# A change to a kernel

A Trainium2 kernel in raw Bass. Each change is traced through the code before it is run; then its result is given, and at the end why.

## The inputs

From the reference program:

~~~python
kernel_name = 'mk_cond_resid_d4_seqx_r4_0da226'
~~~

The reference program's inputs, by name, type and shape:

~~~text
x: float32 [2, 1024, 256]
cond_64: float32 [2, 64]
fside_16xSxS_0: float32 [16, 1024, 1024]
mask_BxS_bf1: bool [2, 1024]
mask_BxS_bk0: bool [2, 1024]
L0_cond_g_norm: float32 [256]
L0_cond_Wq: float32 [256, 1024]
L0_cond_Wkv: float32 [256, 128]
L0_cond_q_scale: float32 [64]
L0_cond_k_scale: float32 [64]
L0_cond_null_attn_bias: float32 [16]
L0_cond_w0: float32 [1, 256]
L0_cond_b0: float32 [256]
L0_cond_g0: float32 [256]
L0_cond_w1: float32 [256, 256]
L0_cond_b1: float32 [256]
L0_cond_g1: float32 [256]
L0_cond_w2: float32 [256, 16]
L0_cond_b2: float32 [16]
L0_cond_Wout: float32 [1024, 256]
L0_cond_g_out: float32 [256]
L1_cond_g_in: float32 [256]
L1_cond_null_attn_bias: float32 [16]
L1_cond_Wq: float32 [256, 1024]
L1_cond_Wkv: float32 [256, 128]
L1_cond_Wo: float32 [1024, 256]
L1_cond_g_out: float32 [256]
L2_cond_wt: float32 [8, 256]
L2_cond_wg: float32 [8, 64]
L2_cond_w_gate: float32 [8, 256, 128]
L2_cond_w_up: float32 [8, 256, 128]
L2_cond_w_down: float32 [8, 128, 256]
L2_cond_sw_gate: float32 [256, 256]
L2_cond_sw_up: float32 [256, 256]
L2_cond_sw_down: float32 [256, 256]
L3_cond_wt: float32 [8, 256]
L3_cond_wg: float32 [8, 64]
L3_cond_w_gate: float32 [8, 256, 128]
L3_cond_w_up: float32 [8, 256, 128]
L3_cond_w_down: float32 [8, 128, 256]
L3_cond_sw_gate: float32 [256, 256]
L3_cond_sw_up: float32 [256, 256]
L3_cond_sw_down: float32 [256, 256]
~~~

## The kernel

This version passes the check below. Parts that the changes do not touch are left out, as marked.

~~~python
import concourse.bass as bass
from concourse import mybir
from contextlib import ExitStack
F32 = mybir.dt.float32
F16 = mybir.dt.float16
I32 = mybir.dt.int32
U8 = mybir.dt.uint8
ALU = mybir.AluOpType
ACT = mybir.ActivationFunctionType
AX = mybir.AxisListType.X
P = 128
B, S, D = 2, 1024, 256
H, DH = 16, 64
INNER = H * DH
TILES = S // P
KC = D // P
HU = 4
HG = H // HU
UNITS = HG * B
STEPS = 2 * TILES
UW = HU * DH
E, M = 8, 128
SM = 256
G = 64
CHUNK = 4
CHUNKS = B * TILES // CHUNK
EB = E + SM // M
WS = 256.0
BIG = 60000.0
NEG = -1.0e30
EPS = 1e-5
TAB = S + P
class Plan:
    def __init__(self):
        self.steps = STEPS * UNITS * HU
        self.groups = []
        self.first_group = []
        for n in range(self.steps):
            self.first_group.append(len(self.groups))
            nk = self.tile(n) + 1
            for j in range(0, nk, 4):
                self.groups.append((n, j, min(4, nk - j)))
        self.first_group.append(len(self.groups))
    def tile(self, n):
        return (n // (UNITS * HU)) % TILES
    def layer(self, n):
        return n // (UNITS * HU * TILES)
    def unit(self, n):
        return n // HU
    def of(self, n):
        return range(self.first_group[n], self.first_group[n + 1])
    def at(self, n):
        return list(self.of(n)) if 0 <= n < self.steps else []
    def groups_done(self, n):
        return self.first_group[n + 1]
def model(nc, a, out):
    plan = Plan()
    N = plan.steps
    ctx = ExitStack()
    with ctx:
        def sb(name, shape, dt=F32):
            return ctx.enter_context(nc.sbuf_tensor(name, shape, dt))
        def pb(name, shape):
            return ctx.enter_context(nc.psum_tensor(name, shape, F32))
        def sem(name):
            return ctx.enter_context(nc.semaphore(name))
        table = nc.dram_tensor("rel_table", (H, P, TAB + P), F32).ap()
# ... lines 68 to 106 left out
        ot_hi = sb("ot_hi", [P, UW], F16)
        ot_lo = sb("ot_lo", [P, UW], F16)
# ... lines 109 to 163 left out
        def moe_view(layer, hl, off, n):
            base = 2 * off_base[off]
            size = off_size[off]
            return moe_h[layer][:, base + hl * size: base + hl * size + n]
        sizes = {"gate": 2048, "up": 2048, "down": 2048, "sgate": 512, "sup": 512, "sdown": 512}
        off_base, off_size, at = {}, {}, 0
        for name, size in sizes.items():
            off_base[name], off_size[name] = at, size
            at += size
        sc = [pb(f"sc{i}", [P, S]) for i in range(2)]
        tp = [pb(f"tp{i}", [P, 512]) for i in range(2)]
        op = pb("op", [P, 512])
        aux = pb("aux", [P, 512])
        def free_banks(n):
            return 0 <= n < N - 4 and all(plan.tile(i) < TILES // 2 for i in range(n + 1, n + 4))
        def banks(n):
            if free_banks(n):
                return aux, sc[n // 2 % 2][:, 512:1024]
            return aux, aux
        def sems(part, names):
            return {name: sem(part + "_" + name) for name in names.split()}
        setup = sems("setup", """mhalf ident rel kn0 place ones penalty big pad nss nrinv nkd nt nka nkb
                    mt mtd cb lg lgh stats rstd z tanh h pt t mm tab""")
        s = sems("attn", """scores bias biased probs
                    pt p_hi p_lo pv
                    q_proj q_ss q_r q_nd q_na q_t q_hi q_lo q_dup q_null null
                    x_st x_rs xn xt xt_hi xt_lo kv kv_act kv_r kv_d kv_v k_dup kt k_hi k_lo
                    d_null p_null denom r_den o_null o_raw o_n ot ot_hi ot_lo y y_s y_acc
                    y_st y_rs y_n x_new""")
        f = sems("moe", """xt xt_hi xt_lo logit shifted exp comb gu tenth leaky h h_hi h_lo down y out""")
        job_done = sem("job_done")
# ... lines 195 to 200 left out
        def bcast(ap, n):
            return bass.AP(ap.tensor, ap.offset, [[0, P], [1, n]])
        def flat(t):
            names_ = {3: "p a b -> p (a b)", 4: "p a b c -> p (a b c)"}
            return t.rearrange(names_[len(t.shape)]) if len(t.shape) > 2 else t
        jobs = []
        for i, pre in ((0, "L0_cond_"), (1, "L1_cond_")):
# ... lines 208 to 215 left out
            def ends(name):
                return moe_view(i, 0, name, sizes[name]), moe_view(i, 1, name, sizes[name])
# ... lines 218 to 228 left out
        PIECE = 256
        pieces = []
        job_end = []
# ... lines 232 to 244 left out
        def kv_acts(T):
            return 5 * min(T + 1, TILES) + 3 * max(0, T + 1 - TILES)
        def load_at(jn):
            return 4 * (jn - 3) + 1 + (TILES * HG // 2 if jn >= 6 else 0)
        def y_adds(u):
            T, at_ = divmod(u, UNITS)
            return T * (UNITS - B) + max(0, at_ - B + 1)
        def load_job(eng, jn):
            if jn >= 2:
                eng.wait_ge(job_done, job_end[jn - 2])
            for src, at_, (c, n_) in jobs[jn][0]:
                eng.dma_start(stage[:, jn % 2, at_:at_ + c * n_].rearrange("p (c n) -> p c n", c=c),
                              src).then_inc(s_stage[jn % 2], 16)
# ... lines 258 to 272 left out
        HEAD_LOADS = 13
        NU = N // HU
        U0 = NU // 2
        STEP_N = UNITS * HU
        FIRST, LAST = -20, N + 8
        TABLE_AT = {-20: 3, -18: 4, -16: 5, -14: 6, -12: 7, -8: 8}
# ... lines 279 to 308 left out
        def _(pool):
            gp = nc.gpsimd
            chain = [0]
            def link(ins):
                chain[0] += 1
                ins.then_inc(pool_chain, 1)
                pool.wait_ge(pool_chain, chain[0])
# ... lines 316 to 326 left out
            def rel_rstd(r):
                pool.wait_ge(setup["stats"], r + 1)
                link(gp.tensor_scalar(r_rs[:, :], r_mv[:, :, 1], EPS, 0.0, ALU.add, ALU.add))
                gp.tensor_tensor(r_rs[:, :], r_rs[:, :], mhalf[:, 0:TILES], ALU.pow).then_inc(setup["rstd"], 1)
# ... lines 331 to 340 left out
            def piece(n):
                jn, hi, lo, at_, w, gain, gc = pieces[n]
                pool.wait_ge(s_stage[jn % 2], stage_value[jn])
                src = stage[:, jn % 2, at_:at_ + w]
                if gain is None:
                    link(gp.tensor_scalar(src, src, WS, 1.0, ALU.mult, ALU.mult))
                else:
                    link(gp.tensor_scalar(src, src, g_in[gain][:, gc:gc + 1], WS, ALU.mult, ALU.mult))
                link(gp.tensor_copy(hi, src))
                gp.tensor_tensor(lo, src, hi, ALU.subtract).then_inc(job_done, 1)
            split = [0]
            def split_to(n):
                while split[0] < n:
                    piece(split[0])
                    split[0] += 1
            pool.wait_ge(s_in["head"], 16 * HEAD_LOADS)
            pool.wait_ge(setup["nss"], 1)
            link(gp.tensor_tensor(null_r[:, :], null_r[:, :], mhalf[:, 0:1], ALU.pow))
            gp.tensor_scalar(null_r[:, :], null_r[:, :], 1e12, 1.0, ALU.min, ALU.mult).then_inc(setup["nrinv"], 1)
            split_to(job_end[0])
            for n in range(FIRST, LAST):
                m, k = divmod(n, HU)
                if TABLE_AT.get(n) == 4:
                    rel_rstd(1)
                if k == 1 and 1 <= m <= NU:
                    u = m - 1
                    pool.wait_ge(s["o_raw"], u + 1)
                    pool.wait_ge(s["r_den"], u + 1)
                    if u >= 1:
                        pool.wait_ge(s["ot"], u)
                    gp.tensor_tensor(o_n[:, :, :], o_raw[:, :, :],
                                     r_den[:, :].unsqueeze(2).to_broadcast([P, HU, DH]), ALU.mult)\
                        .then_inc(s["o_n"], 1)
                if k == 1 and 0 <= m + 3 < U0:
                    u = m + 3
                    pool.wait_ge(s["q_ss"], HU * (u + 1))
                    if u >= 1:
                        pool.wait_ge(s["q_nd"], u)
                    link(gp.tensor_tensor(q_r[:, :], q_ss[:, :], mhalf[:, 0:HU], ALU.pow))
                    link(gp.tensor_scalar(q_r[:, :], q_r[:, :], 1e12 / WS, 1.0, ALU.min, ALU.mult))
# ... lines 381 to 385 left out
                if at_g == 0 and TILES * HG <= g < STEPS * HG:
# ... lines 387 to 389 left out
                    gp.affine_select(out=blk, in_=blk, compare_op=ALU.is_ge, fill=NEG, base=0,
                                     pattern=[[0, HU], [-1, P]], channel_multiplier=1).then_inc(s["bias"], 1)
                if k == 3 and 0 <= m < NU:
                    u = m
                    pool.wait_ge(s["probs"], HU * (u + 1))
                    gp.tensor_tensor(d_null[:, :], neg_max[:, u % 2, :], neg_null[:, u % 2, :], ALU.subtract)\
                        .then_inc(s["d_null"], 1)
                if k == 0 and 2 <= m <= NU + 1 and (m - 2) % UNITS >= B:
                    u = m - 2
                    pool.wait_ge(s["y_s"], u + 1)
# ... lines 400 to 402 left out
                    gp.tensor_tensor(y_t, y_t, y_s[:, :], ALU.add).then_inc(s["y_acc"], 1)
                if k == 0 and 1 <= m <= NU:
                    u = m - 1
                    pool.wait_ge(s["p_null"], u + 1)
# ... lines 407 to 410 left out
                        pool.wait_ge(s["o_raw"], u)
                    gp.tensor_tensor(o_null[:, :, :], null_v[:, :].unsqueeze(1).to_broadcast([P, HU, DH]),
                                     p_null[:, :].unsqueeze(2).to_broadcast([P, HU, DH]), ALU.mult)\
                        .then_inc(s["o_null"], 1)
                for T in range(STEPS):
                    n0 = T * STEP_N
                    if n == n0 - 18:
                        pool.wait_ge(s["x_st"], T + 1)
                        link(gp.tensor_scalar(rstd[:, :], mv[:, :, 1], EPS, 0.0, ALU.add, ALU.add))
                        gp.tensor_tensor(rstd[:, :], rstd[:, :], mhalf[:, 0:B], ALU.pow).then_inc(s["x_rs"], 1)
                    if n == n0 - 12 and T < TILES:
                        pool.wait_ge(s["kv_act"], kv_acts(T))
                        link(gp.tensor_tensor(k_r[:, :], k_ss[:, :], mhalf[:, 0:B], ALU.pow))
                        gp.tensor_scalar(k_r[:, :], k_r[:, :], 1e12 / WS, 1.0, ALU.min, ALU.mult)\
                            .then_inc(s["kv_r"], 1)
                    if n == n0 - 10 and T < TILES:
                        pool.wait_ge(s["kv_d"], T + 1)
                        gp.tensor_copy(k_d[:, :, DH:2 * DH], k_d[:, :, 0:DH]).then_inc(s["k_dup"], 1)
                for p_ in range(STEPS * B):
                    T, bt = divmod(p_, B)
                    mu = T * UNITS + (HG - 1) * B + bt
                    if n == HU * (mu + 2) + 1:
# ... lines 433 to 435 left out
                    if n == HU * (mu + 2) + 3:
                        pool.wait_ge(s["y_n"], p_ + 1)
                        y_t = y_acc[:, bt, :]
                        link(gp.tensor_tensor(y_t, y_t, g_out[T // TILES][:, :], ALU.mult))
                        x_t = x[:, bt * TILES + T % TILES, :]
                        gp.tensor_tensor(x_t, x_t, y_t, ALU.add).then_inc(s["x_new"], 1)
                if n < 0 and split[0] < job_end[2]:
                    split_to(split[0] + 1)
                if k == 2 and job_end[2] <= split[0] < job_end[9] and n >= 2 * HU * load_at(pieces[split[0]][0]):
                    split_to(split[0] + 1)
            split_to(job_end[9])
            pool.wait_ge(s["biased"], N)
            for en in range(2 * CHUNKS * EB):
                if split[0] < len(pieces):
                    split_to(split[0] + 1)
                pool.wait_ge(f["h_hi"], en + 1)
                gp.tensor_tensor(h_lo[:, en % 4, :], h_f[:, en % 2, :], h_hi[:, en % 4, :], ALU.subtract)\
                    .then_inc(f["h_lo"], 1)
        @block.scalar
        def _(act):
# ... lines 456 to 460 left out
            for i, pre in ((0, "L0_cond_"), (1, "L1_cond_")):
                act.dma_start(g_in[i][:, :], a[pre + ("g_norm" if i == 0 else "g_in")].rearrange("(k p) -> p k", p=P),
                              allow_slow_non_contiguous=True).then_inc(s_in["head"], 16)
                act.dma_start(g_out[i][:, :], bcast(a[pre + "g_out"], D)).then_inc(s_in["head"], 16)
# ... lines 465 to 476 left out
            def table_stage(p_):
                r, part = divmod(p_, 4)
                if part == 2:
                    act.wait_ge(setup["z"], r + 1)
                    ac.activation(re, rh, ACT.Tanh, scale=0.5).then_inc(setup["tanh"], 1)
                elif part == 3:
                    for kc in range(KC):
                        act.wait_ge(setup["pt"], KC * r + kc + 1)
                        ac.activation(rht[:, kc, :, :].rearrange("p k n -> p (k n)"), sc[kc][:, :], ACT.Copy)\
                            .then_inc(setup["t"], 1)
            table_stage(2)
            act.wait_ge(setup["nt"], 1)
            ac.activation(kn_a[:, :], aux[:, 0:2 * P].rearrange("p (l n) -> p l n", l=2)[:, :, 0], ACT.Copy)\
                .then_inc(setup["nka"], 1)
            for n in range(FIRST, LAST):
# ... lines 492 to 496 left out
                if 0 <= i < N:
                    w = P * (plan.tile(i) + 1)
# ... lines 499 to 501 left out
                        act.wait_ge(s["pt"], plan.groups_done(i - 2))
                    if i % HU == 0 and u >= 2:
                        act.wait_ge(s["denom"], u - 1)
                    ac.activation(probs[:, i % 2, 0:w], biased[:, i % 2, 0:w], ACT.Exp,
                                  bias=neg_max[:, u % 2, i % HU:i % HU + 1], scale=-1.0,
                                  accum_out=rows[:, u % 2, i % HU:i % HU + 1]).then_inc(s["probs"], 1)
                if k == 3 and 0 <= m + 2 < NU:
                    u = m + 2
                    act.wait_ge(s["q_t"], u + 1)
                    if u >= 2:
                        act.wait_ge(s["scores"], HU * (u - 1))
                    ac.activation(q_b[0:DH, u % 2, :], first[0:DH, :], ACT.Copy).then_inc(s["q_hi"], 1)
                    act.wait_ge(s["q_hi"], u + 1)
                    ac.activation(q_a[0:DH, u % 2, :], q_b[0:DH, u % 2, :], ACT.Copy).then_inc(s["q_dup"], 1)
                if k == 0 and 1 <= m <= NU:
                    u = m - 1
                    act.wait_ge(s["d_null"], u + 1)
                    if u >= 1:
                        act.wait_ge(s["o_null"], u)
                    ac.activation(p_null[:, :], d_null[:, :], ACT.Exp).then_inc(s["p_null"], 1)
                if k == 1 and 0 <= m + 3 < NU:
                    u = m + 3
                    act.wait_ge(s["q_proj"], u + 1)
                    if u < U0:
                        if u >= 1:
                            act.wait_ge(s["q_nd"], u)
                        for h in range(HU):
                            ac.activation(q_sq[:, h, :], first[:, h * DH:(h + 1) * DH], ACT.Square,
                                          accum_out=q_ss[:, h:h + 1]).then_inc(s["q_ss"], 1)
                    ac.activation(q_n[:, u % 2, :], first[:, 0:UW], ACT.Copy, scale=1.0 if u < U0 else DH ** -0.5 / WS)\
                        .then_inc(s["q_na"], 1)
                def small():
                    for T in range(STEPS):
                        n0 = T * STEP_N
                        layer, t = divmod(T, TILES)
                        if n == n0 - 16:
                            act.wait_ge(s["xt"], T + 1)
                            if T >= 2:
                                act.wait_ge(s["q_proj"], UNITS * (T - 1))
                            ac.activation(xt[:, T % 2, 0, :, :, :].rearrange("p b c n -> p (b c n)"), second[:, :], ACT.Copy)\
                                .then_inc(s["xt_hi"], 1)
                        if n == n0 - 12:
                            act.wait_ge(s["kv"], T + 1)
                            if T >= 1:
                                act.wait_ge(s["kt"], T)
                            kv_ps = second[:, 0:B * 2 * DH].rearrange("p (b n) -> p b n", b=B)
                            if layer == 0:
                                for bt in range(B):
                                    ac.activation(k_sq[:, bt, :], kv_ps[:, bt, 0:DH], ACT.Square,
                                                  accum_out=k_ss[:, bt:bt + 1]).then_inc(s["kv_act"], 1)
                                    ac.activation(k_d[:, bt, 0:DH], kv_ps[:, bt, 0:DH], ACT.Copy).then_inc(s["kv_act"], 1)
                            else:
                                for i_ in range(2):
                                    ac.activation(k_d[:, :, i_ * DH:(i_ + 1) * DH], kv_ps[:, :, 0:DH], ACT.Copy,
                                                  scale=1.0 / WS).then_inc(s["kv_act"], 1)
                            ac.activation(v_s[layer][:, t::TILES, 0, :], kv_ps[:, :, DH:2 * DH], ACT.Copy, scale=1.0 / WS)\
                                .then_inc(s["kv_act"], 1)
                        if n == n0 - 8:
                            act.wait_ge(s["kt"], T + 1)
                            ac.activation(k_a[layer][:, :, t * P:(t + 1) * P],
                                          second[:, 0:B * P].rearrange("p (b n) -> p b n", b=B), ACT.Copy)\
                                .then_inc(s["k_hi"], 1)
                    if k == 2 and 0 <= m - 1 < NU:
                        u = m - 1
                        act.wait_ge(s["ot"], u + 1)
                        ac.activation(ot_hi[:, :], second[:, 0:UW], ACT.Copy).then_inc(s["ot_hi"], 1)
                    if k == 3 and 0 <= m - 1 < NU:
                        u = m - 1
                        act.wait_ge(s["y"], u + 1)
                        if u % UNITS < B:
                            if u >= UNITS:
                                act.wait_ge(s["x_new"], (u // UNITS - 1) * B + u % B + 1)
                            dst = y_acc[:, u % B, :]
                        else:
                            if y_adds(u) >= 2:
                                act.wait_ge(s["y_acc"], y_adds(u) - 1)
                            dst = y_s[:, :]
                        ac.activation(dst, second[:, 0:D], ACT.Copy, scale=1.0 / WS).then_inc(s["y_s"], 1)
# ... lines 580 to 591 left out
            def x_hi(cn):
                for kc, bank in enumerate((op, aux)):
                    act.wait_ge(f["xt"], KC * cn + kc + 1)
                    if cn >= 2 and kc == 0:
                        act.wait_ge(f["gu"], EB * (cn - 1))
                    ac.activation(mx_hi[:, cn % 2, kc, :], bank[:, :], ACT.Copy).then_inc(f["xt_hi"], 1)
            def gate_exp(cn):
                act.wait_ge(f["shifted"], cn + 1)
                ac.activation(gl[1][:, :, :], gl[0][:, :, :], ACT.Exp).then_inc(f["exp"], 1)
            x_hi(0)
            gate_exp(0)
            for en in range(2 * CHUNKS * EB):
                cn, e = divmod(en, EB)
                act.wait_ge(f["gu"], en + 1)
                if en >= 1:
                    act.wait_ge(f["leaky"], en)
                ac.activation(g_t, sc[en % 2][:, 0:512], ACT.Copy, scale=0.01 / WS).then_inc(f["tenth"], 1)
                act.wait_ge(f["h"], en + 1)
                if en >= 4:
# ... lines 611 to 617 left out
        def _(dve):
            ve = nc.vector
            chain = [0]
            def link(ins):
                chain[0] += 1
                ins.then_inc(dve_chain, 1)
                dve.wait_ge(dve_chain, chain[0])
# ... lines 625 to 695 left out
            for n in range(FIRST, LAST):
# ... lines 697 to 709 left out
                if 0 <= i < N:
                    w = P * (plan.tile(i) + 1)
# ... lines 712 to 720 left out
                    if g < TILES * HG:
                        dve.wait_ge(s_bias[g % 2], 16 * (g // 2 + 1))
                    else:
                        dve.wait_ge(s["bias"], g - TILES * HG + 1)
                    ve.tensor_tensor_reduce(out=biased[:, i % 2, 0:w], in0=sc[i % 2][:, 0:w],
                                            in1=bias[:, g % 2, i % HU, 0:w], scale=-1.0,
                                            scalar=neg_null[:, u % 2, i % HU:i % HU + 1],
                                            op0=ALU.add, op1=ALU.min,
                                            accum_out=neg_max[:, u % 2, i % HU:i % HU + 1]).then_inc(s["biased"], 1)
                for T in range(STEPS):
                    n0 = T * STEP_N
                    layer, t = divmod(T, TILES)
                    tiles = [bt * TILES + t for bt in range(B)]
                    if n == n0 - 18:
                        if layer == 1:
                            dve.wait_ge(s["x_new"], B * (T - TILES + 1))
                        for bt in range(B):
                            last = ve.bn_stats(st6[:, bt, :], x[:, tiles[bt], :])
                        link(last)
                        for bt in range(B):
                            last = ve.bn_aggr(mv[:, bt, :], st6[:, bt, :])
                        last.then_inc(s["x_st"], 1)
                    if n == n0 - 17:
                        dve.wait_ge(s["x_rs"], T + 1)
                        for bt in range(B):
                            last = ve.tensor_scalar(xn[:, bt, :], x[:, tiles[bt], :], mv[:, bt, 0:1],
                                                    rstd[:, bt:bt + 1], ALU.subtract, ALU.mult)
                        last.then_inc(s["xn"], 1)
                if k == 3 and 0 <= m + 2 < NU:
                    u = m + 2
                    dve.wait_ge(s["q_hi"], u + 1)
                    ve.tensor_tensor(q_a[DH:P, u % 2, :], first[0:DH, :], q_b[0:DH, u % 2, :], ALU.subtract)\
                        .then_inc(s["q_lo"], 1)
                if k == 0 and 0 <= m + 1 < NU:
                    u = m + 1
                    hg = (u % UNITS) // B
                    dve.wait_ge(s["q_null"], u + 1)
                    if u >= 2:
                        dve.wait_ge(s["d_null"], u - 1)
                    ve.scalar_tensor_tensor(neg_null[:, u % 2, :], first[:, 0:HU], -1.0,
                                            null_b[u // U0][:, hg * HU:(hg + 1) * HU], ALU.mult, ALU.subtract)\
                        .then_inc(s["null"], 1)
                def small():
                    for T in range(STEPS):
                        n0 = T * STEP_N
                        layer, t = divmod(T, TILES)
                        if n == n0 - 16:
                            dve.wait_ge(s["xt_hi"], T + 1)
                            ve.tensor_tensor(xt[:, T % 2, 1, :, :, :].rearrange("p b c n -> p (b c n)"), second[:, :],
                                             xt[:, T % 2, 0, :, :, :].rearrange("p b c n -> p (b c n)"), ALU.subtract)\
                                .then_inc(s["xt_lo"], 1)
                        if n == n0 - 12:
                            dve.wait_ge(s["kv_act"], kv_acts(T))
                            kv_ps = second[:, 0:B * 2 * DH].rearrange("p (b n) -> p b n", b=B)
                            ve.scalar_tensor_tensor(v_s[layer][:, t::TILES, 1, :], kv_ps[:, :, DH:2 * DH], 1.0 / WS,
                                                    v_s[layer][:, t::TILES, 0, :], ALU.mult, ALU.subtract)\
                                .then_inc(s["kv_v"], 1)
                        if n == n0 - 8:
                            dve.wait_ge(s["k_hi"], T + 1)
                            cols = slice(t * P, (t + 1) * P)
                            ve.tensor_tensor(k_b[layer][0:DH, :, cols],
                                             second[0:DH, 0:B * P].rearrange("p (b n) -> p b n", b=B),
                                             k_a[layer][0:DH, :, cols], ALU.subtract).then_inc(s["k_lo"], 1)
                    if k == 2 and 0 <= m - 1 < NU:
                        u = m - 1
                        dve.wait_ge(s["ot_hi"], u + 1)
                        ve.tensor_tensor(ot_lo[:, :], second[:, 0:UW], ot_hi[:, :], ALU.subtract).then_inc(s["ot_lo"], 1)
                now = plan.at(n)
                for j in range(max(1, len(now))):
# ... lines 790 to 792 left out
                        dve.wait_ge(s["p_hi"], gi + 1)
                        ve.tensor_tensor(p_lo[:, gi % 4, 0:nb * P], tp[gi % 2][:, 0:nb * P],
                                         p_hi[:, gi % 4, 0:nb * P], ALU.subtract).then_inc(s["p_lo"], 1)
                    if j == 0:
                        small()
                for T in range(TILES):
                    if n == T * STEP_N - 11:
                        dve.wait_ge(s["kv_r"], T + 1)
                        for bt in range(B):
                            last = ve.scalar_tensor_tensor(k_d[:, bt, 0:DH], k_d[:, bt, 0:DH],
                                                           k_r[:, bt:bt + 1], k_scale[:, :], ALU.mult, ALU.mult)
                        last.then_inc(s["kv_d"], 1)
                for p_ in range(STEPS * B):
# ... lines 806 to 815 left out
            def x_lo(cn):
                for kc, bank in enumerate((op, aux)):
                    dve.wait_ge(f["xt_hi"], KC * cn + kc + 1)
                    ve.tensor_tensor(mx_lo[:, cn % 2, kc, :], bank[:, :], mx_hi[:, cn % 2, kc, :], ALU.subtract)\
                        .then_inc(f["xt_lo"], 1)
            def over_e(t_):
                return t_[:, :].unsqueeze(2).to_broadcast([P, CHUNK, E])
            def gate_shift(cn):
                layer, ch = divmod(cn, CHUNKS)
                bt = ch * CHUNK // TILES
                dve.wait_ge(f["logit"], cn + 1)
                link(ve.scalar_tensor_tensor(gl[2][:, :, :], aux[:, 0:CHUNK * E].rearrange("p (t e) -> p t e", t=CHUNK),
                                             0.5 / WS, lg_half[:, layer, bt, :].unsqueeze(1).to_broadcast([P, CHUNK, E]),
                                             ALU.mult, ALU.add))
                link(ve.reduce_max(gm[0][:, :], gl[2][:, :, :], AX))
                ve.tensor_tensor(gl[0][:, :, :], gl[2][:, :, :], over_e(gm[0]), ALU.subtract).then_inc(f["shifted"], 1)
# ... lines 832 to 892 left out
        def _(pe):
            te = nc.tensor
            def three(out_, l_hi, l_lo, r_hi, r_lo, first, last):
                te.matmul(out_, l_hi, r_hi, start=first, stop=False)
                te.matmul(out_, l_hi, r_lo, start=False, stop=False)
                return te.matmul(out_, l_lo, r_hi, start=False, stop=last)
# ... lines 899 to 917 left out
            def table_stage(p_):
# ... lines 919 to 922 left out
                for kc in range(KC):
                    for k in range(TILES):
                        last = te.transpose(sc[kc][:, k * P:(k + 1) * P], rh[:, k, kc * P:(kc + 1) * P], ident[:, :])
                    last.then_inc(setup["pt"], 1)
                pe.wait_ge(setup["t"], KC * (r + 1))
                if r == 0:
                    pe.wait_ge(s_in["w1"], 16)
                    for k in range(TILES):
                        for kc in range(KC):
                            last = te.matmul(sc[k // 4][:, (k % 4) * D:(k % 4 + 1) * D], rht[:, kc, k, :],
                                             w1_sb[:, kc, :], start=(kc == 0), stop=(kc == KC - 1))
                    last.then_inc(setup["mm"], 1)
                else:
                    pe.wait_ge(s_in["w2"], 2 * 16)
                    for i in range(2):
# ... lines 938 to 941 left out
                        last.then_inc(setup["mm"], 1)
            free = {0: [], 1: [], 2: [(setup["nkb"], 1)]}
            def release(b_):
                for sem_, value in free[b_]:
                    pe.wait_ge(sem_, value)
            def take(second_, *after):
                b_ = slot_n // 2 % 2 if second_ and free_banks(slot_n) else 2
                release(b_)
                free[b_] = after
            def pv(gi):
                n, j0, nb = plan.groups[gi]
                layer, h = plan.layer(n), n % HU
                bt = plan.unit(n) % B
                nk = plan.tile(n) + 1
                u = plan.unit(n)
                if gi == plan.first_group[n] and h == 0 and u >= 1:
                    pe.wait_ge(s["o_raw"], u)
                if gi == plan.first_group[n] and plan.unit(n) % UNITS == 0 and h == 0:
                    pe.wait_ge(s["kv_v"], plan.unit(n) // UNITS + 1)
                pe.wait_ge(s["p_lo"], gi + 1)
                o_h = op[:, h * DH:(h + 1) * DH]
                for jj in range(nb):
                    j = j0 + jj
                    v_hi = v_s[layer][:, bt * TILES + j, 0, :]
                    v_lo = v_s[layer][:, bt * TILES + j, 1, :]
                    cols = slice(jj * P, (jj + 1) * P)
                    last = three(o_h, p_hi[:, gi % 4, cols], p_lo[:, gi % 4, cols], v_hi, v_lo,
                                 j == 0, j == nk - 1)
                last.then_inc(s["pv"], 1)
            for n in range(FIRST, LAST):
# ... lines 972 to 977 left out
                if 0 <= i < N:
                    layer, t, u = plan.layer(i), plan.tile(i), plan.unit(i)
# ... lines 980 to 983 left out
                    if h == 0:
                        pe.wait_ge(s["q_dup"], u + 1)
                        pe.wait_ge(s["q_lo"], u + 1)
                        if u % UNITS == 0:
                            pe.wait_ge(s["k_lo"], u // UNITS + 1)
# ... lines 989 to 995 left out
                    for c0 in range(0, w, 512):
                        cw = min(512, w - c0)
                        o_ = sc[i % 2][:, c0:c0 + cw]
                        te.matmul(o_, q_a[:, u % 2, cols], k_a[layer][:, bt, c0:c0 + cw], start=True, stop=False)
                        last = te.matmul(o_, q_b[:, u % 2, cols], k_b[layer][:, bt, c0:c0 + cw],
                                         start=False, stop=True)
                    last.then_inc(s["scores"], 1)
                if k == 3 and 0 <= m + 2 < NU:
                    u = m + 2
                    take(False, (s["q_lo"], u + 1))
                    pe.wait_ge(s["q_na"], u + 1)
                    if u < U0:
                        pe.wait_ge(s["q_nd"], u + 1)
                    for h in range(HU):
                        last = te.transpose(first[0:DH, h * P:(h + 1) * P], q_n[:, u % 2, h * DH:(h + 1) * DH], ident[:, :])
                    last.then_inc(s["q_t"], 1)
                if k == 0 and 0 <= m + 1 < NU:
                    u = m + 1
                    layer = u // U0
                    take(False, (s["null"], u + 1))
                    pe.wait_ge(s["q_dup"], u + 1)
                    if u == 0:
                        pe.wait_ge(setup["big"], 1)
                    for h in range(HU):
                        cols = slice(h * P, (h + 1) * P)
                        te.matmul(first[:, h:h + 1], q_a[:, u % 2, cols], kn_a[:, layer:layer + 1], start=True, stop=False)
                        last = te.matmul(first[:, h:h + 1], q_b[:, u % 2, cols], kn_b[:, layer:layer + 1],
                                         start=False, stop=True)
                    last.then_inc(s["q_null"], 1)
                if k == 1 and 0 <= m + 3 < NU:
                    u = m + 3
                    layer = u // U0
                    T, hg, bt = u // UNITS, (u % UNITS) // B, u % B
                    take(False, (s["q_na"], u + 1), (s["q_ss"], HU * min(u + 1, U0)))
                    if hg == 0:
                        pe.wait_ge(s["xt_lo"], T + 1)
                        if T % TILES == 0:
                            pe.wait_ge(job_done, job_end[3 * layer + 1])
                    for kc in range(KC):
                        cols = slice(hg * UW, (hg + 1) * UW)
                        last = three(first[:, 0:UW], xt[:, T % 2, 0, bt, kc, :], xt[:, T % 2, 1, bt, kc, :],
                                     wq[layer][:, 0, kc, cols], wq[layer][:, 1, kc, cols],
                                     kc == 0, kc == KC - 1)
                    last.then_inc(s["q_proj"], 1)
                def small():
                    for T in range(STEPS):
                        n0 = T * STEP_N
                        layer, t = divmod(T, TILES)
                        if n == n0 - 16:
                            take(True, (s["xt_lo"], T + 1))
                            pe.wait_ge(s["xn"], T + 1)
                            for bt in range(B):
                                for kc in range(KC):
                                    at_ = (bt * KC + kc) * P
                                    last = te.transpose(second[:, at_:at_ + P], xn[:, bt, kc * P:(kc + 1) * P], ident[:, :])
                            last.then_inc(s["xt"], 1)
                        if n == n0 - 12:
                            take(True, (s["kv_v"], T + 1))
                            pe.wait_ge(s["xt_lo"], T + 1)
                            if t == 0:
                                pe.wait_ge(job_done, job_end[3 * layer])
                            for bt in range(B):
                                for kc in range(KC):
                                    last = three(second[:, bt * 2 * DH:(bt + 1) * 2 * DH],
                                                 xt[:, T % 2, 0, bt, kc, :], xt[:, T % 2, 1, bt, kc, :],
                                                 wkv[layer][:, 0, kc, :], wkv[layer][:, 1, kc, :],
                                                 kc == 0, kc == KC - 1)
                            last.then_inc(s["kv"], 1)
                        if n == n0 - 8:
                            take(True, (s["k_lo"], T + 1))
                            if layer == 0:
                                pe.wait_ge(s["k_dup"], T + 1)
                            for bt in range(B):
                                last = te.transpose(second[:, bt * P:(bt + 1) * P], k_d[:, bt, :], ident[:, :])
                            last.then_inc(s["kt"], 1)
                    if k == 2 and 0 <= m - 1 < NU:
                        u = m - 1
                        take(True, (s["ot_lo"], u + 1))
                        pe.wait_ge(s["o_n"], u + 1)
                        o_f = o_n[:, :, :].rearrange("p h d -> p (h d)")
                        for cc in range(UW // P):
                            last = te.transpose(second[:, cc * P:(cc + 1) * P], o_f[:, cc * P:(cc + 1) * P], ident[:, :])
                        last.then_inc(s["ot"], 1)
                    if k == 3 and 0 <= m - 1 < NU:
                        u = m - 1
                        layer, hg = u // U0, (u % UNITS) // B
                        take(True, (s["y_s"], u + 1))
                        if u % U0 == 0:
                            pe.wait_ge(job_done, job_end[3 * layer + 2])
                        for cc in range(UW // P):
                            rows_ = hg * (UW // P) + cc
                            last = three(second[:, 0:D], ot_hi[:, cc * P:(cc + 1) * P], ot_lo[:, cc * P:(cc + 1) * P],
                                         wo[layer][:, 0, rows_, :], wo[layer][:, 1, rows_, :],
                                         cc == 0, cc == UW // P - 1)
                        last.then_inc(s["y"], 1)
# ... lines 1091 to 1122 left out
            def logits(cn):
                layer = cn // CHUNKS
                pe.wait_ge(f["xt_lo"], KC * (cn + 1))
                for i_ in range(CHUNK):
                    cols = slice(i_ * P, (i_ + 1) * P)
                    for kc in range(KC):
                        last = three(aux[:, i_ * E:(i_ + 1) * E], mx_hi[:, cn % 2, kc, cols], mx_lo[:, cn % 2, kc, cols],
                                     wt_s[:, layer, 0, kc, :], wt_s[:, layer, 1, kc, :], kc == 0, kc == KC - 1)
                last.then_inc(f["logit"], 1)
            def gate_up(en):
# ... lines 1133 to 1136 left out
                if cn % CHUNKS == 0:
                    pe.wait_ge(job_done, job_end[9 + 4 * layer] if e >= E else job_end[7 + 4 * layer])
                for name, at_ in (("gate", 0), ("up", 512)):
                    for kc in range(KC):
# ... lines 1141 to 1149 left out
            def down(en):
# ... lines 1151 to 1153 left out
                if cn % CHUNKS == 0:
                    pe.wait_ge(job_done, job_end[9 + 4 * layer] if e >= E else job_end[8 + 4 * layer])
                name, c0 = ("down", e * D) if e < E else ("sdown", (e - E) * D)
                size = 2048 if e < E else 512
# ... lines 1158 to 1179 left out
def kernel(**inputs):
# ... lines 1181 to 1185 left out
    for name, value in inputs.items():
# ... lines 1187 to 1190 left out
        aps[name] = nc.dram_tensor("in_" + name, v.shape, mybir.dt.from_np(v.dtype), kind="ExternalInput").ap()
    out = nc.dram_tensor("out", (B, S, D), F32, kind="ExternalOutput").ap()
# ... lines 1193 to 1195 left out
~~~

## The check

Each version is built for the chip and then run in the instruction-level simulator with its race detector on. The run must end, and the outputs must be finite and agree with the reference within bounds. A version can fail by a data race, a semaphore race, a deadlock, NaN or inf, wrong values, a read of memory that it has not written, or a refusal by the build. The simulator fills memory that was never written with NaN and refuses most reads of bytes that still belong to an earlier tile.

## Change 1, to the kernel above

~~~diff
--- before.py
+++ after.py
@@ -178,7 +178,7 @@
             return 0 <= n < N - 4 and all(plan.tile(i) < TILES // 2 for i in range(n + 1, n + 4))
         def banks(n):
             if free_banks(n):
-                return aux, sc[n // 2 % 2][:, 512:1024]
+                return aux, sc[n % 2][:, 512:1024]
             return aux, aux
         def sems(part, names):
             return {name: sem(part + "_" + name) for name in names.split()}
@@ -371,7 +371,7 @@
                     gp.tensor_tensor(o_n[:, :, :], o_raw[:, :, :],
                                      r_den[:, :].unsqueeze(2).to_broadcast([P, HU, DH]), ALU.mult)\
                         .then_inc(s["o_n"], 1)
-                if k == 1 and 0 <= m + 3 < U0:
+                if k == 2 and 0 <= m + 3 < U0:
                     u = m + 3
                     pool.wait_ge(s["q_ss"], HU * (u + 1))
                     if u >= 1:
@@ -414,16 +414,16 @@
                         .then_inc(s["o_null"], 1)
                 for T in range(STEPS):
                     n0 = T * STEP_N
-                    if n == n0 - 18:
+                    if n == n0 - 17:
                         pool.wait_ge(s["x_st"], T + 1)
                         link(gp.tensor_scalar(rstd[:, :], mv[:, :, 1], EPS, 0.0, ALU.add, ALU.add))
                         gp.tensor_tensor(rstd[:, :], rstd[:, :], mhalf[:, 0:B], ALU.pow).then_inc(s["x_rs"], 1)
-                    if n == n0 - 12 and T < TILES:
+                    if n == n0 - 11 and T < TILES:
                         pool.wait_ge(s["kv_act"], kv_acts(T))
                         link(gp.tensor_tensor(k_r[:, :], k_ss[:, :], mhalf[:, 0:B], ALU.pow))
                         gp.tensor_scalar(k_r[:, :], k_r[:, :], 1e12 / WS, 1.0, ALU.min, ALU.mult)\
                             .then_inc(s["kv_r"], 1)
-                    if n == n0 - 10 and T < TILES:
+                    if n == n0 - 9 and T < TILES:
                         pool.wait_ge(s["kv_d"], T + 1)
                         gp.tensor_copy(k_d[:, :, DH:2 * DH], k_d[:, :, 0:DH]).then_inc(s["k_dup"], 1)
                 for p_ in range(STEPS * B):
@@ -441,7 +441,7 @@
                         gp.tensor_tensor(x_t, x_t, y_t, ALU.add).then_inc(s["x_new"], 1)
                 if n < 0 and split[0] < job_end[2]:
                     split_to(split[0] + 1)
-                if k == 2 and job_end[2] <= split[0] < job_end[9] and n >= 2 * HU * load_at(pieces[split[0]][0]):
+                if k == 3 and job_end[2] <= split[0] < job_end[9] and n >= 2 * HU * load_at(pieces[split[0]][0]):
                     split_to(split[0] + 1)
             split_to(job_end[9])
             pool.wait_ge(s["biased"], N)
@@ -505,8 +505,8 @@
                     ac.activation(probs[:, i % 2, 0:w], biased[:, i % 2, 0:w], ACT.Exp,
                                   bias=neg_max[:, u % 2, i % HU:i % HU + 1], scale=-1.0,
                                   accum_out=rows[:, u % 2, i % HU:i % HU + 1]).then_inc(s["probs"], 1)
-                if k == 3 and 0 <= m + 2 < NU:
-                    u = m + 2
+                if k == 0 and 0 <= m + 1 < NU:
+                    u = m + 1
                     act.wait_ge(s["q_t"], u + 1)
                     if u >= 2:
                         act.wait_ge(s["scores"], HU * (u - 1))
@@ -519,7 +519,7 @@
                     if u >= 1:
                         act.wait_ge(s["o_null"], u)
                     ac.activation(p_null[:, :], d_null[:, :], ACT.Exp).then_inc(s["p_null"], 1)
-                if k == 1 and 0 <= m + 3 < NU:
+                if k == 2 and 0 <= m + 3 < NU:
                     u = m + 3
                     act.wait_ge(s["q_proj"], u + 1)
                     if u < U0:
@@ -534,13 +534,13 @@
                     for T in range(STEPS):
                         n0 = T * STEP_N
                         layer, t = divmod(T, TILES)
-                        if n == n0 - 16:
+                        if n == n0 - 15:
                             act.wait_ge(s["xt"], T + 1)
                             if T >= 2:
                                 act.wait_ge(s["q_proj"], UNITS * (T - 1))
                             ac.activation(xt[:, T % 2, 0, :, :, :].rearrange("p b c n -> p (b c n)"), second[:, :], ACT.Copy)\
                                 .then_inc(s["xt_hi"], 1)
-                        if n == n0 - 12:
+                        if n == n0 - 11:
                             act.wait_ge(s["kv"], T + 1)
                             if T >= 1:
                                 act.wait_ge(s["kt"], T)
@@ -556,7 +556,7 @@
                                                   scale=1.0 / WS).then_inc(s["kv_act"], 1)
                             ac.activation(v_s[layer][:, t::TILES, 0, :], kv_ps[:, :, DH:2 * DH], ACT.Copy, scale=1.0 / WS)\
                                 .then_inc(s["kv_act"], 1)
-                        if n == n0 - 8:
+                        if n == n0 - 7:
                             act.wait_ge(s["kt"], T + 1)
                             ac.activation(k_a[layer][:, :, t * P:(t + 1) * P],
                                           second[:, 0:B * P].rearrange("p (b n) -> p b n", b=B), ACT.Copy)\
@@ -731,7 +731,7 @@
                     n0 = T * STEP_N
                     layer, t = divmod(T, TILES)
                     tiles = [bt * TILES + t for bt in range(B)]
-                    if n == n0 - 18:
+                    if n == n0 - 17:
                         if layer == 1:
                             dve.wait_ge(s["x_new"], B * (T - TILES + 1))
                         for bt in range(B):
@@ -740,18 +740,18 @@
                         for bt in range(B):
                             last = ve.bn_aggr(mv[:, bt, :], st6[:, bt, :])
                         last.then_inc(s["x_st"], 1)
-                    if n == n0 - 17:
+                    if n == n0 - 16:
                         dve.wait_ge(s["x_rs"], T + 1)
                         for bt in range(B):
                             last = ve.tensor_scalar(xn[:, bt, :], x[:, tiles[bt], :], mv[:, bt, 0:1],
                                                     rstd[:, bt:bt + 1], ALU.subtract, ALU.mult)
                         last.then_inc(s["xn"], 1)
-                if k == 3 and 0 <= m + 2 < NU:
-                    u = m + 2
+                if k == 0 and 0 <= m + 1 < NU:
+                    u = m + 1
                     dve.wait_ge(s["q_hi"], u + 1)
                     ve.tensor_tensor(q_a[DH:P, u % 2, :], first[0:DH, :], q_b[0:DH, u % 2, :], ALU.subtract)\
                         .then_inc(s["q_lo"], 1)
-                if k == 0 and 0 <= m + 1 < NU:
+                if k == 1 and 0 <= m + 1 < NU:
                     u = m + 1
                     hg = (u % UNITS) // B
                     dve.wait_ge(s["q_null"], u + 1)
@@ -764,18 +764,18 @@
                     for T in range(STEPS):
                         n0 = T * STEP_N
                         layer, t = divmod(T, TILES)
-                        if n == n0 - 16:
+                        if n == n0 - 15:
                             dve.wait_ge(s["xt_hi"], T + 1)
                             ve.tensor_tensor(xt[:, T % 2, 1, :, :, :].rearrange("p b c n -> p (b c n)"), second[:, :],
                                              xt[:, T % 2, 0, :, :, :].rearrange("p b c n -> p (b c n)"), ALU.subtract)\
                                 .then_inc(s["xt_lo"], 1)
-                        if n == n0 - 12:
+                        if n == n0 - 11:
                             dve.wait_ge(s["kv_act"], kv_acts(T))
                             kv_ps = second[:, 0:B * 2 * DH].rearrange("p (b n) -> p b n", b=B)
                             ve.scalar_tensor_tensor(v_s[layer][:, t::TILES, 1, :], kv_ps[:, :, DH:2 * DH], 1.0 / WS,
                                                     v_s[layer][:, t::TILES, 0, :], ALU.mult, ALU.subtract)\
                                 .then_inc(s["kv_v"], 1)
-                        if n == n0 - 8:
+                        if n == n0 - 7:
                             dve.wait_ge(s["k_hi"], T + 1)
                             cols = slice(t * P, (t + 1) * P)
                             ve.tensor_tensor(k_b[layer][0:DH, :, cols],
@@ -796,7 +796,7 @@
                     if j == 0:
                         small()
                 for T in range(TILES):
-                    if n == T * STEP_N - 11:
+                    if n == T * STEP_N - 10:
                         dve.wait_ge(s["kv_r"], T + 1)
                         for bt in range(B):
                             last = ve.scalar_tensor_tensor(k_d[:, bt, 0:DH], k_d[:, bt, 0:DH],
@@ -945,7 +945,7 @@
                 for sem_, value in free[b_]:
                     pe.wait_ge(sem_, value)
             def take(second_, *after):
-                b_ = slot_n // 2 % 2 if second_ and free_banks(slot_n) else 2
+                b_ = slot_n % 2 if second_ and free_banks(slot_n) else 2
                 release(b_)
                 free[b_] = after
             def pv(gi):
@@ -1000,8 +1000,8 @@
                         last = te.matmul(o_, q_b[:, u % 2, cols], k_b[layer][:, bt, c0:c0 + cw],
                                          start=False, stop=True)
                     last.then_inc(s["scores"], 1)
-                if k == 3 and 0 <= m + 2 < NU:
-                    u = m + 2
+                if k == 0 and 0 <= m + 1 < NU:
+                    u = m + 1
                     take(False, (s["q_lo"], u + 1))
                     pe.wait_ge(s["q_na"], u + 1)
                     if u < U0:
@@ -1009,11 +1009,12 @@
                     for h in range(HU):
                         last = te.transpose(first[0:DH, h * P:(h + 1) * P], q_n[:, u % 2, h * DH:(h + 1) * DH], ident[:, :])
                     last.then_inc(s["q_t"], 1)
-                if k == 0 and 0 <= m + 1 < NU:
+                if k == 1 and 0 <= m + 1 < NU:
                     u = m + 1
                     layer = u // U0
                     take(False, (s["null"], u + 1))
                     pe.wait_ge(s["q_dup"], u + 1)
+                    pe.wait_ge(s["q_lo"], u + 1)
                     if u == 0:
                         pe.wait_ge(setup["big"], 1)
                     for h in range(HU):
@@ -1022,7 +1023,7 @@
                         last = te.matmul(first[:, h:h + 1], q_b[:, u % 2, cols], kn_b[:, layer:layer + 1],
                                          start=False, stop=True)
                     last.then_inc(s["q_null"], 1)
-                if k == 1 and 0 <= m + 3 < NU:
+                if k == 2 and 0 <= m + 3 < NU:
                     u = m + 3
                     layer = u // U0
                     T, hg, bt = u // UNITS, (u % UNITS) // B, u % B
@@ -1041,7 +1042,7 @@
                     for T in range(STEPS):
                         n0 = T * STEP_N
                         layer, t = divmod(T, TILES)
-                        if n == n0 - 16:
+                        if n == n0 - 15:
                             take(True, (s["xt_lo"], T + 1))
                             pe.wait_ge(s["xn"], T + 1)
                             for bt in range(B):
@@ -1049,7 +1050,7 @@
                                     at_ = (bt * KC + kc) * P
                                     last = te.transpose(second[:, at_:at_ + P], xn[:, bt, kc * P:(kc + 1) * P], ident[:, :])
                             last.then_inc(s["xt"], 1)
-                        if n == n0 - 12:
+                        if n == n0 - 11:
                             take(True, (s["kv_v"], T + 1))
                             pe.wait_ge(s["xt_lo"], T + 1)
                             if t == 0:
@@ -1061,7 +1062,7 @@
                                                  wkv[layer][:, 0, kc, :], wkv[layer][:, 1, kc, :],
                                                  kc == 0, kc == KC - 1)
                             last.then_inc(s["kv"], 1)
-                        if n == n0 - 8:
+                        if n == n0 - 7:
                             take(True, (s["k_lo"], T + 1))
                             if layer == 0:
                                 pe.wait_ge(s["k_dup"], T + 1)
@@ -1080,6 +1081,7 @@
                         u = m - 1
                         layer, hg = u // U0, (u % UNITS) // B
                         take(True, (s["y_s"], u + 1))
+                        pe.wait_ge(s["ot_lo"], u + 1)
                         if u % U0 == 0:
                             pe.wait_ge(job_done, job_end[3 * layer + 2])
                         for cc in range(UW // P):
~~~

### Trace

1. Hunks in order.
- `banks` and `take`: the spare bank goes from `n // 2 % 2` to `n % 2` (upper 2 KiB of `sc0`/`sc1`).
- Pool: `q_r` moves k 1→2. `x_rs`, `kv_r`, `k_dup` each move one slot later. The split piece moves k 2→3.
- ACT: `q_hi`/`q_dup` go from slot 4(u-2)+3 to 4(u-1). The `q_proj` eviction moves k 1→2. `xt_hi`, `kv_act`, `k_hi` each move one slot later.
- DVE: `x_st`, `xn`, `xt_lo`, `kv_v`, `k_lo`, `kv_d` each move one slot later. `q_lo` goes to 4(u-1), `null` to 4(u-1)+1.
- PE: `q_t` goes to 4(u-1), `q_null` to 4(u-1)+1 with a new `q_lo` wait, and `q_proj` to k=2. `xt`, `kv`, `kt` move to n0-15, -11, -7. `y` gains a `pe.wait_ge(s["ot_lo"], u + 1)`.

2. Do writer and readers agree on the spare bank? Readers slice with `banks(n)` and PE keys `free` by `slot_n % 2`. Slot 6 (k=2) gives sc[0] and key 0; slot 7 (k=3) gives sc[1] and key 1. Slot 17 (T=1, n0-15) gives sc[1] and key 1. When `free_banks` is false both sides fall to `aux` and key 2. The assignment of `slot_n` is left out, and the diff does not touch it. The two formulas agree.

3. Can the upper half collide with scores? `sc[i]` is 4 KiB, two banks. Tiles 0..3 have w ≤ 512, so their scores stay in the lower bank. `free_banks(n)` demands that for n+1..n+3. Last free slot before tile 4: n+3=127, so n=124, where k=0 carries no spare work. The last uses are `ot` at 122 in sc[0] and `y` at 123 in sc[1]. The first wide scores are step 128 in sc[0]. PE already passed the new `ot_lo` wait at 123, so sc[0] has been drained if step 128 is issued at slot 125. For sc[1], `y` sat at 123 in bank 123//2%2=1 before as well, so its bank is the same; any release in the scores block is left out.

4. Layer boundary: step 255 is wide in sc[1], and slot 255 is free again, with `y` in sc[1]. The old formula also gave 1. Slot 258 (`ot`) uses sc[0], whose last wide step was 254. Scores waits are left out, but two score buffers force steps that far ahead to follow the biased read of 254. Nothing new arises here.

5. Waits once implied by `take`. Does `y` still see `ot_lo`? `ot` and `y` now use different banks in free slots, so the release no longer covers it. Slot 254 puts `ot` in aux and 255 puts `y` in sc[1], and the `q_t` take that used to drain aux at k=3 is gone. The new `pe.wait_ge(s["ot_lo"], u + 1)` covers both cases, and DVE's `ot_lo` itself follows `ot_hi`.

6. Does `ot(u+1)` lack the `y_s` release? It writes sc[0], last freed by `ot_lo(u)`. ACT overwrites `ot_hi` only after `ot` reaches u+2. The Trainium skill's TensorE page says matmuls complete in program order, so `y(u)` has finished reading. `y_s`, `y_acc` keep their own waits.

7. Layer 1 `kt` reads `k_d` with no `k_dup` wait. `kv` at n0-11 and `kt` at n0-7 are both odd: sc[1] in free slots (T=12: 373, 377), aux for T=8 (245, 249). Every take of that bank releases `kv_v`, which follows `kv_act`. The data is ordered. For layer 0, ACT/DVE -11, Pool -11, DVE -10, Pool -9, PE -7 is a forward chain.

8. Query chain, u=0: `q_proj` at slot -10, `q_t` at -4, `q_null` at -3. Scores 0 would be at -3 with i=n+3, the depth that `range(n + 1, n + 4)` suggests. `q_t` one slot earlier feeds `q_dup` and `q_lo`, so the scores wait is met. With i=n+4 it would sit before `q_t`, but then `free_banks` would not cover the step issued in its own slot. The line giving i is left out.

9. `null(u)` on DVE at 4u-3 must precede biased step 4u. With the usual one-slot lag that step is at 4u-2, after it. Were it at 4u-3, it would precede `null`; the offset is left out. A stage per slot, PE n+3 and DVE n+2, fits two score buffers. Middle unit 10: `q_t` 36, `null` 37, biased 40 at 38. Last unit 127: `q_t` 504, `null` 505, biased 508 at 506.

10. Reuse of `q_n[u % 2]`: ACT writes u after `q_proj(u)` at 4(u-3)+2. `q_t(u-2)` was at 4(u-3), earlier on PE and thus complete. `q_a`/`q_b` keep `scores` ≥ HU*(u-1). `neg_null` keeps `d_null` ≥ u-1, produced at 4(u-2)+3, two slots earlier.

11. Does Pool's `q_nd` block, left out, now come too early? Pool delivers `q_r` at k=2. If `q_nd` is at k=2 or later, PE `q_proj` at k=2 needs `null`, `xt_lo`, `kv_v` or `k_lo` from DVE slot k=1, so no cycle. This remains unseen.

12. Aux order for nonfree slots. k0: `q_t`, released by `y_s`. k1: `q_null` (`q_lo`), then a T task (`null`). k2: `q_proj`, then `ot` (`q_na`, `q_ss`). k3: `y` (`ot_lo`). ACT and DVE code has the same order: evictions before `small()`, `null` before `small()`. No inversion.

13. Is ACT's `p_null` at k=0, now behind `q_hi`, a cycle? `q_hi` needs `q_t` in the same PE slot, which is printed ahead of `small` and the left-out tail where `pv` can follow. `pv` waits for `o_raw`, hence `o_null`, hence `p_null`, but `q_t` is already issued. It closes.

14. Split pieces at k=3: `kv` for T=8 waits for `job_end[3]` at slot 245; the gate for job 3 opens at n ≥ 8 and for job 5 at 72. PE and Pool shift together, and there is ample distance. `x_st`/`x_rs` at n0-17 precede `xn` at n0-16 and `xt` at n0-15. `xt` reuse: the last `q_proj` of T-2 is at n0-46.

15. No fault follows from the printed lines. The riskiest access is `y` reading `ot_lo` across different banks, closed by the added `ot_lo` wait. The residual risk is a deadlock or a stale `neg_null` from unseen offsets. The forecast is a pass.

Verdict before the run: it passes the check (chance of passing: 77 in 100).

### Result

The version passed the check.

## Why change 1 passed

A near version failed with a data race:

~~~text
RaceCondition: Single-core race (core 0)
READ(ot_hi) without proper synchronization with prior op WRITE(ot_hi) which is Activation instruction #85, but this READ is only synchronized with Activation instructions through #84.
Prior Instruction I-3847 : ACT Activation wait:S[attn_ot]>=1 out=[dt.float16@ot_hi_set:[[256, 128], [1, 256]]] in=[dt.float32@sc0_set+512:[[1024, 128], [1, 256]], 0, 1, 0] func=ActivationFunctionType.Copy  update:S[attn_ot_hi]++1
[cut]
~~~

From that version to this one:

~~~diff
--- before.py
+++ after.py
@@ -1015,4 +1015,5 @@
                     take(False, (s["null"], u + 1))
                     pe.wait_ge(s["q_dup"], u + 1)
+                    pe.wait_ge(s["q_lo"], u + 1)
                     if u == 0:
                         pe.wait_ge(setup["big"], 1)
@@ -1081,4 +1082,5 @@
                         layer, hg = u // U0, (u % UNITS) // B
                         take(True, (s["y_s"], u + 1))
+                        pe.wait_ge(s["ot_lo"], u + 1)
                         if u % U0 == 0:
                             pe.wait_ge(job_done, job_end[3 * layer + 2])
~~~

The weak point is the read of `ot_hi` and `ot_lo` by the three-matmul sum that signals `y`. In free slots the old `n // 2 % 2` gave `ot` (k == 2) and `y` (k == 3) the same spare bank: slots 6 and 7 both gave 1. The `take` for `y` therefore released `(s["ot_lo"], u + 1)`, which follows `ot_hi`. With `n % 2`, slot 6 takes `sc[0]` and slot 7 takes `sc[1]`, so that release no longer comes with the bank. The rule comes from the code: `take` waits only for what `free[b_]` of its own bank holds.

The line that keeps it right is `pe.wait_ge(s["ot_lo"], u + 1)` after `take(True, (s["y_s"], u + 1))`. Without it, the near version raced. Activation #85 waits for `S[attn_ot]>=1`, reads `sc0_set+512` and writes `ot_hi`: unit 0, slot 6. The unordered reader is likely the matmul of `y` in slot 7; the shown message does not name it.

The other added line, the `q_lo` wait at `q_null`, repeats a wait. `q_t` and `q_null` both take key 2 with no take between them, so the release in `q_null` already waits for `q_lo`. No run isolates either line.

On a chip. No chip run of this version is shown, and a pass in the simulator leaves that open.

The trace in hindsight. Step 5 decided it: it saw that the release no longer covers `ot_lo` once `ot` and `y` use different banks, and that the added wait does. Step 12 lists the `q_lo` release that makes the other new wait redundant.

Step 4, "Nothing new arises here": slot 258 moves from `sc[1]` (258 // 2 % 2 = 1) to `sc[0]`. Step 7, "Every take of that bank releases `kv_v`": only the first take after `kv` does, since `free[b_] = after` replaces the list; at T=12 that is `y` in slot 375, which still precedes `kt`.

Steps 3, 4, 8, 9 and 11 leaned on left-out scores waits, slot offsets or the place of `q_nd`. The run settles those doubts in the simulator: no deadlock and no stale `neg_null`.

To carry over. When a change alters which bank a use takes and waits are attached to banks, list for each pair of uses that now part the data waits the shared bank supplied, and check that each has its own explicit wait.
